# A change to a kernel

A Trainium2 kernel in raw Bass. Each change is traced through the code before it is run; then its result is given, and at the end why.

## The inputs

The reference program's inputs, by name, type and shape:

~~~text
L0_attn_x: float32 [4, 1024, 256]
L0_attn_Wq: float32 [256, 256]
L0_attn_bq: float32 [256]
L0_attn_Wk: float32 [256, 64]
L0_attn_bk: float32 [64]
L0_attn_Wv: float32 [256, 64]
L0_attn_bv: float32 [64]
L0_attn_Wc: float32 [64, 64]
L0_attn_We: float32 [64, 64]
L0_attn_Wo: float32 [256, 256]
L0_attn_bo: float32 [256]
L0_attn_gamma: float32 [256]
L0_attn_beta: float32 [256]
L0_ffn_W_r: float32 [256, 256]
L0_ffn_W_k: float32 [256, 256]
L0_ffn_W_v: float32 [256, 256]
L0_ffn_mu_r: float32 [256]
L0_ffn_mu_k: float32 [256]
~~~

## The kernel

This version passes the check below. Parts that the changes do not touch are left out, as marked.

~~~python
from contextlib import ExitStack
import numpy as np
import concourse.bass as bass
from concourse import mybir
P = 128
ALU = mybir.AluOpType
ACT = mybir.ActivationFunctionType
F32 = mybir.dt.float32
F32R = mybir.dt.float32r
AX_X = mybir.AxisListType.X
LN_EPS = 1e-5
DEN_EPS = 1e-6
def build(nc, x, wq, bq, wk, bk, wv, bv, wc, we, wo, bo, gamma, beta, w_r, w_k, w_v, mu_r, mu_k, out):
    NB, S, D = x.shape
    NC = S // P
    KD = D // P
    G, HD = 4, 16
    KV = G * HD
    HALF = P // 2
    T = NB * P
    XBUF, SLOTS = 3, 6
    assert D == 256 and NB == 4 and KV == wk.shape[1] and NC >= 4
    def chunk_at(dram, n):
        return dram[:, n * P:(n + 1) * P, :].rearrange("b t d -> t b d")
    with ExitStack() as ctx:
        def sb(name, *shape):
            return ctx.enter_context(nc.sbuf_tensor(name, [P, *shape], F32))
        def pair(name, *shape):
            return [sb(f"{name}{i}", *shape) for i in range(2)]
        def sem(name):
            return ctx.enter_context(nc.semaphore(name))
        def bank(name, *shape):
            return ctx.enter_context(nc.psum_tensor(name, [P, *shape], F32))
        def flat(t):
            names = "abcd"[:len(t.shape) - 1]
            return t[:] if len(names) == 1 else t[:].rearrange(f"p {' '.join(names)} -> p ({' '.join(names)})")
        def view(t, start, *shape):
            part = flat(t)[:, start:start + int(np.prod(shape))]
            names = "abcd"[:len(shape)]
            return part.rearrange(f"p ({' '.join(names)}) -> p {' '.join(names)}", **dict(zip(names, shape)))
        ps_z = bank("ps_z", G, 512)
        ps_y = bank("ps_y", 512)
        x0, x1, x2 = bank("ps_x0", 512), bank("ps_x1", 512), bank("ps_x2", 512)
        z0, z1, z2, z3 = (ps_z[:, g, :] for g in range(G))
        ident = sb("ident", P)
# ... lines 46 to 53 left out
        wcT, cewe = sb("wcT", 64), sb("cewe", KV)
        wkv_sb, bkv_bc = sb("wkv_sb", KD, 2 * KV), sb("bkv_bc", 2 * KV)
        bq_col, neg_bq, bq_1 = sb("bq_col", 2), sb("neg_bq", 2), sb("bq_1", 2)
        gamma_bc, beta_bc, bo_bc = sb("gamma_bc", D), sb("beta_bc", D), sb("bo_bc", D)
        mu_r_col, mu_k_col = sb("mu_r_col", KD), sb("mu_k_col", KD)
        wq_sb, wo_sb = sb("wq_sb", KD, 2, P), sb("wo_sb", 2, D)
        wrT, wkT, wvT = sb("wrT", KD, D), sb("wkT", KD, D), sb("wvT", KD, D)
        x_in = [sb(f"x_in{i}", NB, D) for i in range(XBUF)]
        a_tok, abo_tok, xb_tok = pair("a_tok", NB, D), pair("abo_tok", NB, D), pair("xb_tok", NB, D)
        x2_tok = [sb(f"x2_tok{i}", NB, D) for i in range(3)]
        stats0, mv0, rstd0, neg_mean0, nbias0 = sb("stats0", NB, 6), sb("mv0", NB, 2), sb("rstd0", NB), sb("neg_mean0", NB), sb("nbias0", NB)
        aT = sb("aT", KD, T)
        eq, qf = sb("eq", 2, T), pair("qf", 2, T)
        kb, ek, kf = sb("kb", NB, KV), sb("ek", NB, KV), sb("kf", NB, G, 2, HD)
        v_half, v_pad = sb("v_half", NB, 2, KV), pair("v_pad", NB, 2, G, 2, HD)
        kfT = pair("kfT", 2 * NB, 2, HALF)
        ksum = pair("ksum", NB, P)
        prod = sb("prod", 2, T)
        rden, rden_bc = sb("rden", P), pair("rden_bc", NB, 2, P)
        tail = pair("tail", NB, 2, HD)
        state = sb("state", SLOTS, NB, 2, HD)
        probs = pair("probs", G, 2 * P)
        oT = pair("oT", 2, NB, P)
        ka_p, wv_p = ([ctx.enter_context(nc.sbuf_tensor(f"{name}_{part}", [P, *shape], F32R)) for part in ("high", "low")]
                      for name, shape in (("ka", (2, T)), ("wv", (KD, D))))
        s_kd = sem("kf_doubled")
        wr_p = [ctx.enter_context(nc.sbuf_tensor(f"wr_{part}", [P, *(KD, D)], F32R)) for part in ("high", "low")]
        wr_split = sem("wr_split")
        xr_p = [ctx.enter_context(nc.sbuf_tensor(f"xr_{part}", [P, KD, T], F32R)) for part in ("high", "low")]
        s_xrh, s_xrl = sem("xr_high"), sem("xr_low")
        s_kah, s_kal, wv_split = sem("kact_high"), sem("kact_low"), sem("wv_split")
        y_tok, z_tok = sb("y_tok", NB, D), sb("z_tok", NB, D)
        stats1, mv1, rstd1 = sb("stats1", NB, 6), sb("mv1", NB, 2), sb("rstd1", NB)
        neg_mean1, nbias1 = sb("neg_mean1", NB), sb("nbias1", NB)
        s_nb1, s_n1 = sem("nbias1_ready"), sem("y_scaled")
        stats2, mv2, rstd2, neg_mean2, nbias2 = sb("stats2", NB, 6), sb("mv2", NB, 2), sb("rstd2", NB), sb("neg_mean2", NB), sb("nbias2", NB)
        zT, dz = sb("zT", KD, NB, P + 1), sb("dz", KD, NB, P)
        xk, xr = sb("xk", KD, NB, P), sb("xr", KD, NB, P)
# ... lines 92 to 100 left out
        prep_ps, prep_sb, ffn_w_ps, ffn_w_sb = sem("prep_ps"), sem("prep_sb"), sem("ffn_weights_ps"), sem("ffn_weights_ready")
        s_st0, s_rs0, s_nb0, s_a, s_xb, s_ab = (
            sem("stats0_done"), sem("rstd0_done"), sem("nbias0_ready"), sem("a_ready"), sem("xbeta_ready"), sem("abo_ready"))
        s_aT_ps, s_aT, s_q_ps, s_nq, s_eq, s_qf = (
            sem("aT_ps"), sem("aT_ready"), sem("q_ps"), sem("negq"), sem("expq"), sem("qf_ready"))
# ... lines 106 to 109 left out
        s_prod, s_den_ps, s_rden, s_rb_ps, s_rb = (
            sem("prod_ready"), sem("den_ps"), sem("rden_ready"), sem("rdenbc_ps"), sem("rdenbc_ready"))
# ... lines 112 to 115 left out
        s_zT_ps, s_zcar, s_zT, s_dz, s_xk, s_xr = (
            sem("zT_ps"), sem("zshift_ready"), sem("zT_ready"), sem("dz_ready"), sem("xk_ready"), sem("xr_ready"))
        s_last, s_den = sem("last_out_ready"), sem("den_ready")
        s_k_ps, s_rl, s_ka, s_r_ps, s_th, s_v_ps, s_gt, s_out = (
            sem("k_ps"), sem("relu_ready"), sem("kact_ready"), sem("r_ps"), sem("tanh_ready"), sem("v_ps"),
            sem("gated_ready"), sem("out_ready"))
        LAST = NC - 1
        FIRST = LAST - 2
        block = ctx.enter_context(nc.Block())
        kv_loads = [(wk_in[:], wk.rearrange("(k p) n -> p k n", p=P)), (wv_in[:], wv.rearrange("(k p) n -> p k n", p=P))]
        c_loads = [(wc_in[0:64, :], wc), (we_in[0:64, :], we)]
        bias_loads = [(bkv_col[0:64, 0:1], bk.rearrange("(n o) -> n o", o=1)),
                      (bkv_col[0:64, 1:2], bv.rearrange("(n o) -> n o", o=1))]
        q_loads = [(wq_in[:], wq.rearrange("(k p) n -> p k n", p=P))]
# ... lines 130 to 136 left out
        KV_IN, C_IN, BIAS_IN, Q_IN, FFN_IN, ROWS_IN = (
# ... lines 138 to 141 left out
            def load(n):
                if n >= XBUF:
                    sp.wait_ge(s_xb, n - XBUF + 1)
                    sp.wait_ge(s_a, 4 * (n - XBUF) + 4)
                sp.dma_start(x_in[n % XBUF][:], chunk_at(x, n)).then_inc(x_loaded[n % XBUF], 16)
# ... lines 147 to 175 left out
        def _(pool):
            PL = nc.gpsimd
            links = [0]
            def link(ins):
                links[0] += 1
                ins.then_inc(pool_link, 1)
                pool.wait_ge(pool_link, links[0])
            def rstd(dst, mv, done, value):
                PL.tensor_tensor(dst[:], mv[:, :, 1], ln_eps[:], ALU.add).then_inc(done, 1)
                pool.wait_ge(done, value)
                PL.tensor_tensor(dst[:], dst[:], neg_half[:], ALU.pow).then_inc(done, 1)
            def scale_and_bias(n, mv, neg_mean, dst, nbias, stats_done, done, bias_done):
                pool.wait_ge(stats_done, 8 * n + 8)
                PL.tensor_tensor(neg_mean[:], mv[:, :, 0], neg_one[:], ALU.mult).then_inc(bias_done, 1)
                rstd(dst, mv, done, 2 * n + 1)
                pool.wait_ge(done, 2 * n + 2)
                pool.wait_ge(bias_done, 2 * n + 1)
                PL.tensor_tensor(nbias[:], neg_mean[:], dst[:], ALU.mult).then_inc(bias_done, 1)
            def norm_x(n):
                if n >= 1:
                    pool.wait_ge(s_a, 4 * n)
                scale_and_bias(n, mv0, neg_mean0, rstd0, nbias0, s_st0, s_rs0, s_nb0)
            def first_norm(m):
                pool.wait_ge(s_st1, 8 * m + 8)
                if m >= 1:
                    pool.wait_ge(s_x2, 4 * m)
                rstd(rstd1, mv1, s_rs1, 2 * m + 1)
# ... lines 203 to 211 left out
            def second_norm(m):
                if m >= 1:
                    pool.wait_ge(s_z, 4 * m)
                scale_and_bias(m, mv2, neg_mean2, rstd2, nbias2, s_st2, s_rs2, s_nb2)
            def add_bo(n):
                pool.wait_ge(s_a, 4 * n + 4)
                if n >= 2:
                    pool.wait_ge(s_y, 2 * n - 2)
                PL.tensor_tensor(abo_tok[n % 2][:], a_tok[n % 2][:], bo_bc[:].unsqueeze(1).to_broadcast([P, NB, D]),
                                 ALU.add).then_inc(s_ab, 1)
            def add_beta(n):
                if n >= 2:
                    pool.wait_ge(s_x2, 4 * n - 4)
                pool.wait_ge(x_loaded[n % XBUF], x_value(n))
                PL.tensor_tensor(xb_tok[n % 2][:], x_in[n % XBUF][:], beta_bc[:].unsqueeze(1).to_broadcast([P, NB, D]),
                                 ALU.add).then_inc(s_xb, 1)
            def denominator_terms(n):
                pool.wait_ge(s_ks, 4 * n + 4)
                pool.wait_ge(s_qf, 2 * n + 2)
                if n >= 1:
                    pool.wait_ge(s_den_ps, n)
                PL.tensor_tensor(prod[:], qf[n % 2][:], flat(ksum[n % 2]).unsqueeze(1).to_broadcast([P, 2, T]),
                                 ALU.mult).then_inc(s_prod, 1)
            def token_difference(m):
                for k in range(KD):
                    pool.wait_ge(s_zT, 2 * m + k + 1)
                    if m >= 1:
                        pool.wait_ge(s_xr, 2 * m - 1 + k)
                    PL.tensor_tensor(dz[:, k], zT[:, k, :, 1:P + 1], zT[:, k, :, 0:P], ALU.subtract).then_inc(s_dz, 1)
            def finish(m):
                for i in range(2):
                    pool.wait_ge(s_gt, 2 * m + i + 1)
                    if m >= 1:
                        pool.wait_ge(out_stored[i], 16 * m)
                    PL.tensor_tensor(out_tok[:, 2 * i:2 * i + 2, :], tanh_r[:, i].rearrange("p (b d) -> p b d", b=2),
                                     x2_tok[m % 3][:, 2 * i:2 * i + 2, :], ALU.add).then_inc(s_out, 1)
            def low_parts(parts, whole, high, value, done):
                for k in range(KD):
                    pool.wait_ge(high, value + k + 1)
                    PL.tensor_tensor(flat(parts[1])[:, k * T:(k + 1) * T], whole(k),
                                     flat(parts[0])[:, k * T:(k + 1) * T].bitcast(F32), ALU.subtract).then_inc(done, 1)
            def step(c):
                n, m, f = c + 1, c - 1, c - 2
                if f >= 0:
                    token_difference(f)
                if n + 1 < NC:
                    norm_x(n + 1)
                if f >= 0:
                    add_bo(n)
                    first_norm(m)
                    add_beta(n)
                    denominator_terms(n)
                    second_norm(m)
                else:
                    if m >= 0:
                        scale_and_bias(m, mv1, neg_mean1, rstd1, nbias1, s_st1, s_rs1, s_nb1)
                        scale_residual(m)
                    else:
                        pool.wait_ge(s_kf, 2 * n + 2)
                    add_bo(n)
                    if m < 0:
                        add_beta(n)
                        pool.wait_ge(wr_split, 1)
                        PL.tensor_tensor(wr_p[1][:], wrT[:], wr_p[0][:].bitcast(F32), ALU.subtract).then_inc(wr_split, 1)
                    denominator_terms(n)
                    if m >= 0:
                        second_norm(m)
                        add_beta(n)
                    else:
                        pool.wait_ge(wv_split, 1)
                        PL.tensor_tensor(wv_p[1][:], wvT[:], wv_p[0][:].bitcast(F32), ALU.subtract).then_inc(wv_split, 1)
                if f >= 0:
                    finish(f)
            def low_xr(m):
                pool.wait_ge(s_r_ps, 2 * m)
                low_parts(xr_p, lambda k: xr[:, k].rearrange("p b t -> p (b t)"), s_xrh, 2 * (m - FIRST), s_xrl)
            def low_ka(m):
                pool.wait_ge(s_v_ps, 2 * m)
                low_parts(ka_p, lambda k: k_act[:, k, :], s_kah, 2 * m, s_kal)
            def finale(c):
                m, f = c - 1, c - 2
                token_difference(f)
                first_norm(m)
                low_xr(f)
                second_norm(m)
                low_ka(f)
                first_norm(c)
                token_difference(m)
                low_xr(m)
                second_norm(c)
# ... lines 302 to 345 left out
        def _(pe):
# ... lines 347 to 355 left out
            def keys_values(n):
                pe.wait_ge(s_aT, 2 * n + 2)
                for b in range(NB):
                    for k in range(KD):
                        last = mm(x0[:, b * P:(b + 1) * P], aT[:, k, b * P:(b + 1) * P], wkv_sb[:, k, :],
                                  start=(k == 0), stop=(k == KD - 1))
                last.then_inc(s_kv_ps, 1)
            def queries(n, a, bk_):
                for k in range(KD):
                    last = mm(bk_[:, :], wq_sb[:, k, a, :], aT[:, k, :], start=(k == 0), stop=(k == KD - 1))
                last.then_inc(s_q_ps, 1)
            def mix_r_parts(m, i, bk_):
                pe.wait_ge(s_xrh, 2 * (m - FIRST) + 2)
                for b in (2 * i, 2 * i + 1):
                    out = bk_[:, (b % 2) * D:(b % 2 + 1) * D]
                    for k in range(KD):
                        for part in range(2):
                            mm(out, xr_p[0][:, k, b * P:(b + 1) * P], wr_p[part][:, k, :], start=(k == 0 and part == 0), stop=False)
                    if b == 0:
                        pe.wait_ge(s_xrl, 2 * (m - FIRST) + 2)
                    for k in range(KD):
                        last = mm(out, xr_p[1][:, k, b * P:(b + 1) * P], wr_p[0][:, k, :], start=False, stop=(k == KD - 1))
                last.then_inc(s_r_ps, 1)
            def keys_transposed(n):
                pe.wait_ge(s_kf, 2 * n + 2)
                if n >= 1:
                    pe.wait_ge(s_kd, n)
                for b in range(NB):
                    last = tr(x2[:, b * P:(b + 1) * P], kf[:, b, :, :, :], ident[:])
                last.then_inc(s_kT_ps, 1)
# ... lines 386 to 394 left out
            def denominators(n):
                pe.wait_ge(s_prod, n + 1)
                for a in range(2):
                    for b in range(NB):
                        last = mm(x0[32 * b:32 * b + 32, 0:P], head_cols[:, a, :], prod[:, a, b * P:(b + 1) * P],
                                  start=(a == 0), stop=(a == 1), skip_group_check=True)
                last.then_inc(s_den_ps, 1)
# ... lines 402 to 409 left out
            def scores(c, b):
                if b == 0:
                    pe.wait_ge(s_kT, 2 * c + 2)
                    pe.wait_ge(s_qf, 2 * c + 2)
                    if c:
                        pe.wait_ge(s_pr, 8 * c)
                elif b == 1 and c < LAST:
                    pe.wait_ge(s_rb, c + 1)
                else:
                    pe.wait_ge(s_pr, 8 * c + 2 * b)
                for u in range(2):
                    for g in range(G):
                        rows, t0 = slice(32 * g, 32 * g + 32), b * P + HALF * u
                        last = mm(ps_z[:, g, u * P:(u + 1) * P], kfT[c % 2][rows, 2 * b + u, :, :],
                                  qf[c % 2][rows, :, t0:t0 + HALF], start=True, stop=True, skip_group_check=True)
                        if u and g % 2:
                            last.then_inc(s_sc, 1)
            def outputs(c, b):
                if b == 0:
                    pe.wait_ge(s_vp, 4 * c + 4)
                    pe.wait_ge(s_state, 4 * c + 3)
                if c or b:
                    pe.wait_ge(s_oT, 4 * c + b)
                off = (b % 2) * 2 * P
                for u in range(2):
                    slot, t0 = (2 * c + u) % SLOTS, b * P + HALF * u
                    for g in range(G):
                        rows = slice(32 * g, 32 * g + 32)
                        mm(ps_y[rows, off + u * P:off + (u + 1) * P], state[rows, slot, b, :, :],
                           qf[c % 2][rows, :, t0:t0 + HALF], start=(u == 0), stop=False, skip_group_check=True)
                pe.wait_ge(s_pr, 8 * c + 2 * b + 2)
                for u in range(2):
                    for g in range(G):
                        last = mm(ps_y[32 * g:32 * g + 32, off + u * P:off + (u + 1) * P], v_pad[c % 2][:, b, u, g, :, :],
                                  probs[b % 2][:, g, u * P:(u + 1) * P], start=False, stop=True, skip_group_check=True)
                last.then_inc(s_o, 1)
            def out_projection(m, i, bk_):
                for b in (2 * i, 2 * i + 1):
                    pe.wait_ge(s_oT, 4 * m + b + 1)
                    for a in range(2):
                        last = mm(bk_[:, (b % 2) * D:(b % 2 + 1) * D], oT[m % 2][:, a, b, :], wo_sb[:, a, :],
                                  start=(a == 0), stop=(a == 1))
                last.then_inc(s_y_ps, 1)
            def transpose_z(m, bk0, bk1):
                for b in range(NB):
                    pe.wait_ge(s_z, 4 * m + b + 1)
                    for k, bk_ in ((0, bk0), (1, bk1)):
                        last = tr(bk_[:, b * P:(b + 1) * P], z_tok[:, b, k * P:(k + 1) * P], ident[:])
                        if b == NB - 1:
                            last.then_inc(s_zT_ps, 1)
            def mix_k(m, n, bk_):
                for k in range(KD):
                    pe.wait_ge(s_xk, 2 * m + k + 1)
                    last = mm(bk_[:, :], wkT[:, k, n * P:(n + 1) * P], xk[:, k, :, :], start=(k == 0), stop=(k == KD - 1))
                last.then_inc(s_k_ps, 1)
            def mix_r(m, i, bk_):
                pe.wait_ge(s_xr, 2 * m + 2)
                for b in (2 * i, 2 * i + 1):
                    for k in range(KD):
                        last = mm(bk_[:, (b % 2) * D:(b % 2 + 1) * D], xr[:, k, b, :], wrT[:, k, :],
                                  start=(k == 0), stop=(k == KD - 1))
                last.then_inc(s_r_ps, 1)
            def mix_v_parts(m, i, bk_):
                pe.wait_ge(s_kah, 2 * m + 2)
# ... lines 474 to 483 left out
            def ffn_weight(i, bk_):
                for k in range(KD):
                    for n in range(KD):
                        last = tr(bk_[:, (k * KD + n) * P:(k * KD + n + 1) * P], ffn_in[i][:, n, k * P:(k + 1) * P], ident[:])
                last.then_inc(ffn_w_ps, 1)
            def step(c):
# ... lines 490 to 499 left out
                if m >= 0:
                    if f >= 0:
                        pe.wait_ge(s_zT, 2 * f + 2)
                    else:
                        pe.wait_ge(ffn_w_sb, 3)
                    out_projection(m, 0, x1)
                    pe.wait_ge(s_aT, 2 * n + 1)
                    out_projection(m, 1, x2)
                scores(c, 1)
                if m < 0:
                    pe.wait_ge(ffn_w_in, FFN_IN)
                    pe.wait_ge(s_qf, 2)
                    ffn_weight(0, x1)
                keys_values(n)
                if f >= 0:
                    pe.wait_ge(s_y, 2 * m + 1)
                    mix_r(f, 0, x1)
                    pe.wait_ge(s_y, 2 * m + 2)
                    mix_r(f, 1, x2)
                outputs(c, 0)
                scores(c, 2)
                pe.wait_ge(s_kv, 2 * n + 2)
                queries(n, 0, x0)
                if f >= 0:
                    pe.wait_ge(s_th, 2 * f + 1)
                elif m >= 0:
                    pe.wait_ge(s_y, 2 * m + 1)
                else:
                    pe.wait_ge(ffn_w_sb, 1)
                queries(n, 1, x1)
                outputs(c, 1)
                if f >= 0:
                    pe.wait_ge(s_th, 2 * f + 2)
                elif m >= 0:
                    pe.wait_ge(s_y, 2 * m + 2)
                keys_transposed(n)
                state_increments(n)
                scores(c, 3)
                pe.wait_ge(s_qf, 2 * n + 2)
                if f >= 0:
                    mix_k(f, 0, x1)
                    pe.wait_ge(s_tail, n + 1)
                    mix_k(f, 1, x0)
                elif m < 0:
                    ffn_weight(1, x1)
                outputs(c, 2)
                if f >= 0:
                    pe.wait_ge(s_rl, 2 * f + 2)
                else:
                    pe.wait_ge(s_tail, n + 1)
                    if m < 0:
                        pe.wait_ge(ffn_w_sb, 2)
                        ffn_weight(2, x1)
                if f >= 0:
# ... lines 554 to 625 left out
            def keep_busy(count):
                for _ in range(count):
                    mm(z3[:, 0:P], ident[:], ident[:], start=True, stop=True)
# ... lines 629 to 677 left out
        def _(act):
            AC = nc.scalar
            def copy(dst, src, **kw):
                return AC.activation(dst, src, ACT.Copy, **kw)
            def a_out(n, k):
                if n >= 1:
                    act.wait_ge(s_q_ps, 2 * n)
                act.wait_ge(s_aT_ps, 2 * n + k + 1)
                copy(aT[:, k, :], (x2, x0)[k][:, :]).then_inc(s_aT, 1)
            def keys(n):
                act.wait_ge(s_kv, 2 * n + 1)
                if n >= 1:
                    act.wait_ge(s_kf, 2 * n)
                AC.activation(ek[:], kb[:], ACT.Exp).then_inc(s_ek, 1)
                act.wait_ge(s_kv, 2 * n + 2)
                copy(v_half[0:HALF, :, 0, :], v_half[0:HALF, :, 1, :]).then_inc(s_vh, 1)
            def queries(n, a, bk_):
                act.wait_ge(s_q_ps, 2 * n + a + 1)
                if n >= 1:
                    act.wait_ge(s_qf, 2 * n - 1 + a)
                AC.activation(eq[:, a, :], bk_[:, :], ACT.Relu, bias=neg_bq[:, a:a + 1], scale=-1.0).then_inc(s_nq, 1)
                act.wait_ge(s_nq, 2 * n + a + 1)
                AC.activation(eq[:, a, :], eq[:, a, :], ACT.Exp, scale=-1.0).then_inc(s_eq, 1)
            def values(n):
                act.wait_ge(s_kv, 2 * n + 2)
                if n >= 2:
                    act.wait_ge(s_o, 4 * n - 4)
                for j in range(2):
                    for u in range(2):
                        copy(v_pad[n % 2][HALF * j:HALF * j + HALF, :, u, :, j, :],
                             v_half[HALF * u:HALF * u + HALF, :, 1, :].rearrange("p b (g d) -> p b g d", d=HD)
                             ).then_inc(s_vp, 1)
            def double_keys(n):
                act.wait_ge(s_kf, 2 * n + 2)
                copy(kf[:, :, :, 1, :], kf[:, :, :, 0, :]).then_inc(s_kd, 1)
            def state_blocks(n):
                act.wait_ge(s_tail, n + 1)
                for u in range(2):
                    for j in range(2):
                        copy(state[:, (2 * n + 1 + u) % SLOTS, :, j, :], tail[n % 2][:, :, u, :],
                             scale=row_mask[:, j:j + 1]).then_inc(s_state, 1)
            def keys_transposed(n):
                act.wait_ge(s_ks, 4 * n + 4)
                if n >= 2:
                    act.wait_ge(s_sc, 8 * n - 8)
                for j in range(2):
                    copy(kfT[n % 2][:, :, j, :], x2[:, :].rearrange("p (r s) -> p r s", s=HALF),
                         scale=row_mask[:, j:j + 1]).then_inc(s_kT, 1)
            def reciprocals(n):
                act.wait_ge(s_rb_ps, n + 1)
                if n >= 2:
                    act.wait_ge(s_oT, 4 * n - 4)
                copy(rden_bc[n % 2][:].rearrange("p b a t -> p b (a t)"), ps_z[:, :, 0:2 * P]).then_inc(s_rb, 1)
            def normalise_x(n):
                act.wait_ge(x_loaded[n % XBUF], x_value(n))
                act.wait_ge(s_nb0, 2 * n + 2)
                if n >= 2:
                    act.wait_ge(s_aT_ps, 2 * n - 2)
                    act.wait_ge(s_ab, n - 1)
                for b in range(NB):
                    AC.activation(a_tok[n % 2][:, b, :], x_in[n % XBUF][:, b, :], ACT.Identity, bias=nbias0[:, b:b + 1],
                                  scale=rstd0[:, b:b + 1]).then_inc(s_a, 1)
            def normalise_y(m):
                act.wait_ge(s_nb1, 2 * m + 2)
                for b in range(NB):
                    AC.activation(y_tok[:, b, :], y_tok[:, b, :], ACT.Identity, bias=nbias1[:, b:b + 1],
                                  scale=rstd1[:, b:b + 1]).then_inc(s_n1, 1)
            def normalise_z(m):
                act.wait_ge(s_nb2, 2 * m + 2)
                if m >= 1:
                    act.wait_ge(s_zT_ps, 2 * m)
                for b in range(NB):
                    AC.activation(z_tok[:, b, :], x2_tok[m % 3][:, b, :], ACT.Identity, bias=nbias2[:, b:b + 1],
                                  scale=rstd2[:, b:b + 1]).then_inc(s_z, 1)
            def shift_z(m, bk0, bk1):
                if m >= 1:
                    act.wait_ge(s_xr, 2 * m)
                copy(zT[:, :, :, 0], zT[:, :, :, P]).then_inc(s_zcar, 1)
                act.wait_ge(s_zcar, m + 1)
                for k, bk_ in ((0, bk0), (1, bk1)):
                    act.wait_ge(s_zT_ps, 2 * m + k + 1)
                    copy(zT[:, k, :, 1:P + 1], bk_[:, :].rearrange("p (b t) -> p b t", b=NB)).then_inc(s_zT, 1)
            def channel_k(m, n, bk_, parts=False):
                act.wait_ge(s_k_ps, 2 * m + n + 1)
                if m >= 1:
                    act.wait_ge(s_v_ps, 2 * m)
                AC.activation(k_act[:, n, :], bk_[:, :], ACT.Relu).then_inc(s_rl, 1)
                act.wait_ge(s_rl, 2 * m + n + 1)
                AC.activation(k_act[:, n, :], k_act[:, n, :], ACT.Square).then_inc(s_ka, 1)
                if parts:
                    act.wait_ge(s_ka, 2 * m + n + 1)
                    copy(ka_p[0][:, n, :], k_act[:, n, :]).then_inc(s_kah, 1)
            def gate_r(m, i, bk_):
                act.wait_ge(s_r_ps, 2 * m + i + 1)
                if m >= 1:
                    act.wait_ge(s_out, 2 * m - 1 + i)
                AC.activation(tanh_r[:, i, :], bk_[:, :], ACT.Tanh, scale=0.5).then_inc(s_th, 1)
            def high_part(parts, whole, ready, value, done, ks=range(KD)):
                for k in ks:
                    act.wait_ge(ready, value + k + 1)
                    copy(flat(parts[0])[:, k * T:(k + 1) * T], whole(k)).then_inc(done, 1)
            def step(c):
                n, m, f = c + 1, c - 1, c - 2
                if f >= 0:
                    shift_z(f, x0, x1)
                a_out(n, 0)
                reciprocals(c)
                a_out(n, 1)
                if c == 0:
                    act.wait_ge(ffn_w_ps, 1)
                    copy(flat(wrT), x1[:, :]).then_inc(ffn_w_sb, 1)
                if n + 1 < NC:
                    normalise_x(n + 1)
                keys(n)
                if f >= 0:
                    gate_r(f, 0, x1)
                if c == 1:
                    normalise_y(m)
                double_keys(n)
                if c == 0:
                    act.wait_ge(ffn_w_sb, 1)
                    copy(flat(wr_p[0]), flat(wrT)).then_inc(wr_split, 1)
                if f >= 0:
                    gate_r(f, 1, x2)
                queries(n, 0, x0)
                queries(n, 1, x1)
                values(n)
                state_blocks(n)
                if c == 0:
                    act.wait_ge(ffn_w_ps, 2)
                    copy(flat(wkT), x1[:, :]).then_inc(ffn_w_sb, 1)
                if f >= 0:
                    channel_k(f, 0, x1, True)
                    channel_k(f, 1, x0, True)
                if c == 0:
                    act.wait_ge(ffn_w_ps, 3)
                    copy(flat(wvT), x1[:, :], scale=0.5).then_inc(ffn_w_sb, 1)
                    act.wait_ge(ffn_w_sb, 3)
                    copy(flat(wv_p[0]), flat(wvT)).then_inc(wv_split, 1)
                keys_transposed(n)
                if m >= 0:
                    normalise_z(m)
            def high_xr(m):
                act.wait_ge(s_r_ps, 2 * m)
                high_part(xr_p, lambda k: xr[:, k].rearrange("p b t -> p (b t)"), s_xr, 2 * m, s_xrh)
            def finale(c):
                m, f = c - 1, c - 2
                act.wait_ge(s_rb_ps, c + 1)
                act.wait_ge(s_oT, 4 * c - 4)
                for b, bk_ in ((0, ps_y), (1, x2), (2, x0), (3, x1)):
                    copy(rden_bc[c % 2][:, b].rearrange("p a t -> p (a t)"), bk_[:, 0:2 * P]).then_inc(s_rb, 1)
                shift_z(f, x0, x1)
                high_xr(f)
                channel_k(f, 0, z0, True)
                channel_k(f, 1, z1, True)
                gate_r(f, 0, z2)
                gate_r(f, 1, z3)
                normalise_z(m)
                shift_z(m, x0, x2)
# ... lines 837 to 883 left out
        def _(dve):
            V = nc.vector
            def row_stats(src, stats, done, value, rows):
                for b in rows:
                    V.bn_stats(stats[:, b, :], src[:, b, :]).then_inc(done, 1)
            def row_means(stats, mv, done, value):
                dve.wait_ge(done, value + NB)
                V.memset(wait_carrier[:], 0.0)
                for b in range(NB):
                    V.bn_aggr(mv[:, b, :], stats[:, b, :]).then_inc(done, 1)
            def norm_x(n):
                dve.wait_ge(x_loaded[n % XBUF], x_value(n))
                if n >= 1:
                    dve.wait_ge(s_nb0, 2 * n)
                row_stats(x_in[n % XBUF], stats0, s_st0, 8 * n, range(NB))
                row_means(stats0, mv0, s_st0, 8 * n)
            def keys_values(n):
                dve.wait_ge(s_kv_ps, n + 1)
                if n >= 1:
                    dve.wait_ge(s_vp, 4 * n)
                    dve.wait_ge(s_dS_ps, n)
                kv = x0[:, :].rearrange("p (b n) -> p b n", b=NB)
                bias = bkv_bc[:].unsqueeze(1).to_broadcast([P, NB, 2 * KV])
                V.tensor_tensor(kb[:], kv[:, :, 0:KV], bias[:, :, 0:KV], ALU.add).then_inc(s_kv, 1)
                V.tensor_tensor(v_half[:, :, 1, :], kv[:, :, KV:2 * KV], bias[:, :, KV:2 * KV], ALU.add).then_inc(s_kv, 1)
# ... lines 909 to 916 left out
            def queries(n, a, bk_):
                dve.wait_ge(s_eq, 2 * n + a + 1)
                V.scalar_tensor_tensor(out=qf[n % 2][:, a, :], in0=bk_[:, :], scalar=bq_1[:, a:a + 1],
                                       in1=eq[:, a, :], op0=ALU.add, op1=ALU.max).then_inc(s_qf, 1)
# ... lines 921 to 928 left out
            def states(n):
                dve.wait_ge(s_dS_ps, n + 1)
                V.tensor_tensor(tail[n % 2][:], x0[:, 0:NB * 2 * HD].rearrange("p (b u d) -> p b u d", b=NB, u=2),
                                tail[(n - 1) % 2][:, :, 1:2, :].to_broadcast([P, NB, 2, HD]), ALU.add).then_inc(s_tail, 1)
# ... lines 933 to 939 left out
            def prepare_denominators():
                dve.wait_ge(s_ks, 4)
                dve.wait_ge(s_qf, 2)
                V.tensor_tensor(prod[:], qf[0][:], flat(ksum[0]).unsqueeze(1).to_broadcast([P, 2, T]),
                                ALU.mult).then_inc(s_prod, 1)
            def mask(c, b):
                if c or b >= 2:
                    dve.wait_ge(s_o, 4 * c + b - 1)
                dve.wait_ge(s_sc, 8 * c + 2 * b + 2)
                V.tensor_tensor(probs[b % 2][:].rearrange("p g (r s) -> p g r s", s=HALF),
                                ps_z[:, :, 0:2 * P].rearrange("p g (r s) -> p g r s", s=HALF),
                                causal[:].unsqueeze(1).unsqueeze(1).to_broadcast([P, G, 4, HALF]),
                                ALU.mult).then_inc(s_pr, 2)
            def divide(c, b):
                dve.wait_ge(s_o, 4 * c + b + 1)
                if b == 0:
                    dve.wait_ge(s_rb, c + 1)
                    if c >= 2:
                        dve.wait_ge(s_y_ps, 2 * c - 2)
                elif c == LAST:
                    dve.wait_ge(s_rb, c + b + 1)
                off = (b % 2) * 2 * P
                V.tensor_tensor(oT[c % 2][:, :, b, :].rearrange("p a (u s) -> p a u s", u=2),
                                ps_y[:, off:off + 2 * P].rearrange("p (u a s) -> p a u s", u=2, a=2),
                                rden_bc[c % 2][:, b, :, :].rearrange("p a (u s) -> p a u s", u=2), ALU.mult).then_inc(s_oT, 1)
            def add_residual(m, i, bk_):
                if i == 0:
                    dve.wait_ge(s_ab, m + 1)
                    if m >= 1:
                        dve.wait_ge(s_x2, 4 * m)
                        dve.wait_ge(s_rs1, 2 * m)
                dve.wait_ge(s_y_ps, 2 * m + i + 1)
                V.tensor_tensor(y_tok[:, 2 * i:2 * i + 2, :], bk_[:, :].rearrange("p (b d) -> p b d", b=2),
                                abo_tok[m % 2][:, 2 * i:2 * i + 2, :], ALU.add).then_inc(s_y, 1)
                dve.wait_ge(s_y, 2 * m + i + 1)
                row_stats(y_tok, stats1, s_st1, 8 * m, (2 * i, 2 * i + 1))
                if i == 1:
                    row_means(stats1, mv1, s_st1, 8 * m)
            def centre(m):
                dve.wait_ge(s_st1, 8 * m + 8)
                for b in range(NB):
                    V.scalar_tensor_tensor(out=y_tok[:, b, :], in0=y_tok[:, b, :], scalar=mv1[:, b, 0:1], in1=gamma_bc[:],
                                           op0=ALU.subtract, op1=ALU.mult).then_inc(s_t, 1)
            def second_residual(m):
                dve.wait_ge(s_rs1, 2 * m + 2)
                dve.wait_ge(s_xb, m + 1)
                if m >= 3:
                    dve.wait_ge(s_out, 2 * m - 4)
                    dve.wait_ge(s_z, 4 * m - 8)
                for b in range(NB):
                    dve.wait_ge(s_t, 4 * m + b + 1)
                    V.scalar_tensor_tensor(out=x2_tok[m % 3][:, b, :], in0=y_tok[:, b, :], scalar=rstd1[:, b:b + 1],
                                           in1=xb_tok[m % 2][:, b, :], op0=ALU.mult, op1=ALU.add).then_inc(s_x2, 1)
# ... lines 993 to 999 left out
            def token_shift(m, k, dst, mu, done, read):
                if m >= 1:
                    dve.wait_ge(read, 2 * m)
                dve.wait_ge(s_dz, 2 * m + k + 1)
                V.scalar_tensor_tensor(out=dst[:, k], in0=dz[:, k], scalar=mu[:, k:k + 1],
                                       in1=zT[:, k, :, 0:P], op0=ALU.mult, op1=ALU.add).then_inc(done, 1)
            def token_difference(m):
                for k in range(KD):
                    dve.wait_ge(s_zT, 2 * m + k + 1)
                    V.tensor_tensor(dz[:, k], zT[:, k, :, 1:P + 1], zT[:, k, :, 0:P], ALU.subtract).then_inc(s_dz, 1)
            for_k, for_r = (xk, mu_k_col, s_xk, s_k_ps), (xr, mu_r_col, s_xr, s_r_ps)
            def gate(m, i, bk_):
                dve.wait_ge(s_th, 2 * m + i + 1)
                dve.wait_ge(s_v_ps, 2 * m + i + 1)
                V.scalar_tensor_tensor(out=tanh_r[:, i, :], in0=tanh_r[:, i, :], scalar=1.0, in1=bk_[:, :],
                                       op0=ALU.add, op1=ALU.mult).then_inc(s_gt, 1)
            def step(c):
# ... lines 1017 to 1030 left out
                keys_values(n)
                centre(m)
                key_features(n)
                second_residual(m)
                divide(c, 0)
                mask(c, 2)
                queries(n, 0, x0)
                token_shift(f, 0, *for_k)
                token_shift(f, 1, *for_k)
                queries(n, 1, x1)
                divide(c, 1)
                states(n)
                key_sums(n)
                second_stats(m)
                mask(c, 3)
                divide(c, 2)
# ... lines 1047 to 1052 left out
            def low_part(m, n):
                dve.wait_ge(s_kah, 2 * m + n + 1)
                if m >= 1:
                    dve.wait_ge(s_v_ps, 2 * m)
                V.tensor_tensor(ka_p[1][:, n, :], k_act[:, n, :], ka_p[0][:, n, :].bitcast(F32), ALU.subtract).then_inc(s_kal, 1)
# ... lines 1058 to 1135 left out
            def norm_x_scale(n):
                dve.wait_ge(s_st0, 8 * n + 8)
                dve.wait_ge(s_rs0, 2 * n + 2)
                for b in range(NB):
                    V.tensor_scalar(a_tok[n % 2][:, b, :], x_in[n][:, b, :], mv0[:, b, 0:1], rstd0[:, b:b + 1], ALU.subtract,
                                    ALU.mult).then_inc(s_a, 1)
# ... lines 1142 to 1160 left out
_INS = ['L0_attn_x', 'L0_attn_Wq', 'L0_attn_bq', 'L0_attn_Wk', 'L0_attn_bk', 'L0_attn_Wv', 'L0_attn_bv', 'L0_attn_Wc',
        'L0_attn_We', 'L0_attn_Wo', 'L0_attn_bo', 'L0_attn_gamma', 'L0_attn_beta', 'L0_ffn_W_r', 'L0_ffn_W_k',
        'L0_ffn_W_v', 'L0_ffn_mu_r', 'L0_ffn_mu_k']
def kernel(**inputs):
# ... lines 1165 to 1170 left out
    for name in _INS:
        a = _np.ascontiguousarray(inputs[name])
        arrays[f"in_{name}_dram"] = a
        args.append(nc.dram_tensor(f"in_{name}_dram", a.shape, _mybir.dt.from_np(a.dtype), kind="ExternalInput").ap())
    args.append(nc.dram_tensor("out_dram", inputs['L0_attn_x'].shape, _mybir.dt.float32, kind="ExternalOutput").ap())
# ... lines 1176 to 1179 left out
~~~

## The check

Each version is built for the chip and then run in the instruction-level simulator with its race detector on. The run must end, and the outputs must be finite and agree with the reference within bounds. A version can fail by a data race, a semaphore race, a deadlock, NaN or inf, wrong values, a read of memory that it has not written, or a refusal by the build. The simulator fills memory that was never written with NaN and refuses most reads of bytes that still belong to an earlier tile.

## Change 1, to the kernel above

~~~diff
--- before.py
+++ after.py
@@ -57,7 +57,7 @@
         gamma_bc, beta_bc, bo_bc = sb("gamma_bc", D), sb("beta_bc", D), sb("bo_bc", D)
         mu_r_col, mu_k_col = sb("mu_r_col", KD), sb("mu_k_col", KD)
         wq_sb, wo_sb = sb("wq_sb", KD, 2, P), sb("wo_sb", 2, D)
-        wrT, wkT, wvT = sb("wrT", KD, D), sb("wkT", KD, D), sb("wvT", KD, D)
+        wkT = sb("wkT", KD, D)
         x_in = [sb(f"x_in{i}", NB, D) for i in range(XBUF)]
         a_tok, abo_tok, xb_tok = pair("a_tok", NB, D), pair("abo_tok", NB, D), pair("xb_tok", NB, D)
         x2_tok = [sb(f"x2_tok{i}", NB, D) for i in range(3)]
@@ -68,7 +68,7 @@
         v_half, v_pad = sb("v_half", NB, 2, KV), pair("v_pad", NB, 2, G, 2, HD)
         kfT = pair("kfT", 2 * NB, 2, HALF)
         ksum = pair("ksum", NB, P)
-        prod = sb("prod", 2, T)
+        prod = eq
         rden, rden_bc = sb("rden", P), pair("rden_bc", NB, 2, P)
         tail = pair("tail", NB, 2, HD)
         state = sb("state", SLOTS, NB, 2, HD)
@@ -77,12 +77,17 @@
         ka_p, wv_p = ([ctx.enter_context(nc.sbuf_tensor(f"{name}_{part}", [P, *shape], F32R)) for part in ("high", "low")]
                       for name, shape in (("ka", (2, T)), ("wv", (KD, D))))
         s_kd = sem("kf_doubled")
-        wr_p = [ctx.enter_context(nc.sbuf_tensor(f"wr_{part}", [P, *(KD, D)], F32R)) for part in ("high", "low")]
-        wr_split = sem("wr_split")
-        xr_p = [ctx.enter_context(nc.sbuf_tensor(f"xr_{part}", [P, KD, T], F32R)) for part in ("high", "low")]
-        s_xrh, s_xrl = sem("xr_high"), sem("xr_low")
+        wq_p, wr_p, wk_p = ([ctx.enter_context(nc.sbuf_tensor(f"{name}_{part}", [P, *shape], F32R)) for part in ("high", "low")]
+                               for name, shape in (("wq", (KD, 2, P)), ("wr", (KD, D)), ("wk", (KD, D))))
+        wq_split, wr_split, wk_split = sem("wq_split"), sem("wr_split"), sem("wk_split")
+        aT_p, shift_p = ([ctx.enter_context(nc.sbuf_tensor(f"{name}_{part}", [P, KD, T], F32R)) for part in ("high", "low")]
+                         for name in ("aT", "shift"))
+        xr_p = xk_p = shift_p
+        s_aTh, s_aTl, s_xrh, s_xrl, s_xkh, s_xkl = (
+            sem("aT_high"), sem("aT_low"), sem("xr_high"), sem("xr_low"), sem("xk_high"), sem("xk_low"))
         s_kah, s_kal, wv_split = sem("kact_high"), sem("kact_low"), sem("wv_split")
-        y_tok, z_tok = sb("y_tok", NB, D), sb("z_tok", NB, D)
+        y_tok, z_tok = sb("y_tok", NB, D), a_tok
+        wrT, wvT = view(y_tok, 0, KD, D), view(y_tok, KD * D, KD, D)
         stats1, mv1, rstd1 = sb("stats1", NB, 6), sb("mv1", NB, 2), sb("rstd1", NB)
         neg_mean1, nbias1 = sb("neg_mean1", NB), sb("nbias1", NB)
         s_nb1, s_n1 = sem("nbias1_ready"), sem("y_scaled")
@@ -120,7 +125,6 @@
             sem("k_ps"), sem("relu_ready"), sem("kact_ready"), sem("r_ps"), sem("tanh_ready"), sem("v_ps"),
             sem("gated_ready"), sem("out_ready"))
         LAST = NC - 1
-        FIRST = LAST - 2
         block = ctx.enter_context(nc.Block())
         kv_loads = [(wk_in[:], wk.rearrange("(k p) n -> p k n", p=P)), (wv_in[:], wv.rearrange("(k p) n -> p k n", p=P))]
         c_loads = [(wc_in[0:64, :], wc), (we_in[0:64, :], we)]
@@ -257,9 +261,17 @@
                 if n + 1 < NC:
                     norm_x(n + 1)
                 if f >= 0:
+                    if f >= 1:
+                        pool.wait_ge(s_k_ps, 2 * f)
+                    low_parts(xr_p, lambda k: xr[:, k].rearrange("p b t -> p (b t)"), s_xrh, 2 * f, s_xrl)
+                    first_norm(m)
                     add_bo(n)
-                    first_norm(m)
+                    if f >= 1:
+                        pool.wait_ge(s_q_ps, 2 * n)
+                    low_parts(aT_p, lambda k: aT[:, k, :], s_aTh, 2 * n - 6, s_aTl)
                     add_beta(n)
+                    pool.wait_ge(s_r_ps, 2 * f + 2)
+                    low_parts(xk_p, lambda k: xk[:, k].rearrange("p b t -> p (b t)"), s_xkh, 2 * f, s_xkl)
                     denominator_terms(n)
                     second_norm(m)
                 else:
@@ -271,6 +283,8 @@
                     add_bo(n)
                     if m < 0:
                         add_beta(n)
+                        pool.wait_ge(wq_split, 1)
+                        PL.tensor_tensor(wq_p[1][:], wq_sb[:], wq_p[0][:].bitcast(F32), ALU.subtract).then_inc(wq_split, 1)
                         pool.wait_ge(wr_split, 1)
                         PL.tensor_tensor(wr_p[1][:], wrT[:], wr_p[0][:].bitcast(F32), ALU.subtract).then_inc(wr_split, 1)
                     denominator_terms(n)
@@ -280,11 +294,13 @@
                     else:
                         pool.wait_ge(wv_split, 1)
                         PL.tensor_tensor(wv_p[1][:], wvT[:], wv_p[0][:].bitcast(F32), ALU.subtract).then_inc(wv_split, 1)
+                        pool.wait_ge(wk_split, 1)
+                        PL.tensor_tensor(wk_p[1][:], wkT[:], wk_p[0][:].bitcast(F32), ALU.subtract).then_inc(wk_split, 1)
                 if f >= 0:
                     finish(f)
             def low_xr(m):
                 pool.wait_ge(s_r_ps, 2 * m)
-                low_parts(xr_p, lambda k: xr[:, k].rearrange("p b t -> p (b t)"), s_xrh, 2 * (m - FIRST), s_xrl)
+                low_parts(xr_p, lambda k: xr[:, k].rearrange("p b t -> p (b t)"), s_xrh, 2 * m, s_xrl)
             def low_ka(m):
                 pool.wait_ge(s_v_ps, 2 * m)
                 low_parts(ka_p, lambda k: k_act[:, k, :], s_kah, 2 * m, s_kal)
@@ -292,6 +308,7 @@
                 m, f = c - 1, c - 2
                 token_difference(f)
                 first_norm(m)
+                pool.wait_ge(s_k_ps, 2 * f)
                 low_xr(f)
                 second_norm(m)
                 low_ka(f)
@@ -364,15 +381,34 @@
                 for k in range(KD):
                     last = mm(bk_[:, :], wq_sb[:, k, a, :], aT[:, k, :], start=(k == 0), stop=(k == KD - 1))
                 last.then_inc(s_q_ps, 1)
+            def query_parts(n, a, bk_):
+                pe.wait_ge(s_aTh, 2 * n - 4)
+                for k in range(KD):
+                    for part in range(2):
+                        mm(bk_[:, :], wq_p[part][:, k, a, :], aT_p[0][:, k, :], start=(k == 0 and part == 0), stop=False)
+                pe.wait_ge(s_aTl, 2 * n - 4)
+                for k in range(KD):
+                    last = mm(bk_[:, :], wq_p[0][:, k, a, :], aT_p[1][:, k, :], start=False, stop=(k == KD - 1))
+                last.then_inc(s_q_ps, 1)
+            def mix_k_parts(m, n, bk_):
+                cols = slice(n * P, (n + 1) * P)
+                for k in range(KD):
+                    pe.wait_ge(s_xkh, 2 * m + k + 1)
+                    for part in range(2):
+                        mm(bk_[:, :], wk_p[part][:, k, cols], xk_p[0][:, k, :], start=(k == 0 and part == 0), stop=False)
+                for k in range(KD):
+                    pe.wait_ge(s_xkl, 2 * m + k + 1)
+                    last = mm(bk_[:, :], wk_p[0][:, k, cols], xk_p[1][:, k, :], start=False, stop=(k == KD - 1))
+                last.then_inc(s_k_ps, 1)
             def mix_r_parts(m, i, bk_):
-                pe.wait_ge(s_xrh, 2 * (m - FIRST) + 2)
+                pe.wait_ge(s_xrh, 2 * m + 2)
                 for b in (2 * i, 2 * i + 1):
                     out = bk_[:, (b % 2) * D:(b % 2 + 1) * D]
                     for k in range(KD):
                         for part in range(2):
                             mm(out, xr_p[0][:, k, b * P:(b + 1) * P], wr_p[part][:, k, :], start=(k == 0 and part == 0), stop=False)
                     if b == 0:
-                        pe.wait_ge(s_xrl, 2 * (m - FIRST) + 2)
+                        pe.wait_ge(s_xrl, 2 * m + 2)
                     for k in range(KD):
                         last = mm(out, xr_p[1][:, k, b * P:(b + 1) * P], wr_p[0][:, k, :], start=False, stop=(k == KD - 1))
                 last.then_inc(s_r_ps, 1)
@@ -454,7 +490,7 @@
                 for b in range(NB):
                     pe.wait_ge(s_z, 4 * m + b + 1)
                     for k, bk_ in ((0, bk0), (1, bk1)):
-                        last = tr(bk_[:, b * P:(b + 1) * P], z_tok[:, b, k * P:(k + 1) * P], ident[:])
+                        last = tr(bk_[:, b * P:(b + 1) * P], z_tok[m % 2][:, b, k * P:(k + 1) * P], ident[:])
                         if b == NB - 1:
                             last.then_inc(s_zT_ps, 1)
             def mix_k(m, n, bk_):
@@ -513,20 +549,28 @@
                 keys_values(n)
                 if f >= 0:
                     pe.wait_ge(s_y, 2 * m + 1)
-                    mix_r(f, 0, x1)
+                    pe.wait_ge(wr_split, 2)
+                    mix_r_parts(f, 0, x1)
                     pe.wait_ge(s_y, 2 * m + 2)
-                    mix_r(f, 1, x2)
+                    mix_r_parts(f, 1, x2)
                 outputs(c, 0)
                 scores(c, 2)
                 pe.wait_ge(s_kv, 2 * n + 2)
-                queries(n, 0, x0)
+                if f >= 0:
+                    pe.wait_ge(wq_split, 2)
+                    query_parts(n, 0, x0)
+                else:
+                    queries(n, 0, x0)
                 if f >= 0:
                     pe.wait_ge(s_th, 2 * f + 1)
                 elif m >= 0:
                     pe.wait_ge(s_y, 2 * m + 1)
                 else:
                     pe.wait_ge(ffn_w_sb, 1)
-                queries(n, 1, x1)
+                if f >= 0:
+                    query_parts(n, 1, x1)
+                else:
+                    queries(n, 1, x1)
                 outputs(c, 1)
                 if f >= 0:
                     pe.wait_ge(s_th, 2 * f + 2)
@@ -537,9 +581,10 @@
                 scores(c, 3)
                 pe.wait_ge(s_qf, 2 * n + 2)
                 if f >= 0:
-                    mix_k(f, 0, x1)
+                    pe.wait_ge(wk_split, 2)
+                    mix_k_parts(f, 0, x1)
                     pe.wait_ge(s_tail, n + 1)
-                    mix_k(f, 1, x0)
+                    mix_k_parts(f, 1, x0)
                 elif m < 0:
                     ffn_weight(1, x1)
                 outputs(c, 2)
@@ -695,6 +740,7 @@
                 act.wait_ge(s_q_ps, 2 * n + a + 1)
                 if n >= 1:
                     act.wait_ge(s_qf, 2 * n - 1 + a)
+                    act.wait_ge(s_den_ps, n)
                 AC.activation(eq[:, a, :], bk_[:, :], ACT.Relu, bias=neg_bq[:, a:a + 1], scale=-1.0).then_inc(s_nq, 1)
                 act.wait_ge(s_nq, 2 * n + a + 1)
                 AC.activation(eq[:, a, :], eq[:, a, :], ACT.Exp, scale=-1.0).then_inc(s_eq, 1)
@@ -744,10 +790,11 @@
                                   scale=rstd1[:, b:b + 1]).then_inc(s_n1, 1)
             def normalise_z(m):
                 act.wait_ge(s_nb2, 2 * m + 2)
+                act.wait_ge(s_ab, min(m + 3, NC))
                 if m >= 1:
                     act.wait_ge(s_zT_ps, 2 * m)
                 for b in range(NB):
-                    AC.activation(z_tok[:, b, :], x2_tok[m % 3][:, b, :], ACT.Identity, bias=nbias2[:, b:b + 1],
+                    AC.activation(z_tok[m % 2][:, b, :], x2_tok[m % 3][:, b, :], ACT.Identity, bias=nbias2[:, b:b + 1],
                                   scale=rstd2[:, b:b + 1]).then_inc(s_z, 1)
             def shift_z(m, bk0, bk1):
                 if m >= 1:
@@ -783,9 +830,14 @@
                 a_out(n, 0)
                 reciprocals(c)
                 a_out(n, 1)
+                if f >= 0:
+                    if f >= 1:
+                        act.wait_ge(s_k_ps, 2 * f)
+                    high_part(xr_p, lambda k: xr[:, k].rearrange("p b t -> p (b t)"), s_xr, 2 * f, s_xrh)
+                    high_part(aT_p, lambda k: aT[:, k, :], s_aT, 2 * n, s_aTh)
                 if c == 0:
                     act.wait_ge(ffn_w_ps, 1)
-                    copy(flat(wrT), x1[:, :]).then_inc(ffn_w_sb, 1)
+                    copy(wrT[:].rearrange("p a b -> p (a b)"), x1[:, :]).then_inc(ffn_w_sb, 1)
                 if n + 1 < NC:
                     normalise_x(n + 1)
                 keys(n)
@@ -796,11 +848,17 @@
                 double_keys(n)
                 if c == 0:
                     act.wait_ge(ffn_w_sb, 1)
-                    copy(flat(wr_p[0]), flat(wrT)).then_inc(wr_split, 1)
+                    copy(flat(wq_p[0]), flat(wq_sb)).then_inc(wq_split, 1)
+                    copy(flat(wr_p[0]), wrT[:].rearrange("p a b -> p (a b)")).then_inc(wr_split, 1)
                 if f >= 0:
                     gate_r(f, 1, x2)
                 queries(n, 0, x0)
+                if f >= 0:
+                    act.wait_ge(s_r_ps, 2 * f + 2)
+                    high_part(xk_p, lambda k: xk[:, k].rearrange("p b t -> p (b t)"), s_xk, 2 * f, s_xkh, (0,))
                 queries(n, 1, x1)
+                if f >= 0:
+                    high_part(xk_p, lambda k: xk[:, k].rearrange("p b t -> p (b t)"), s_xk, 2 * f, s_xkh, (1,))
                 values(n)
                 state_blocks(n)
                 if c == 0:
@@ -811,10 +869,12 @@
                     channel_k(f, 1, x0, True)
                 if c == 0:
                     act.wait_ge(ffn_w_ps, 3)
-                    copy(flat(wvT), x1[:, :], scale=0.5).then_inc(ffn_w_sb, 1)
+                    copy(wvT[:].rearrange("p a b -> p (a b)"), x1[:, :], scale=0.5).then_inc(ffn_w_sb, 1)
                     act.wait_ge(ffn_w_sb, 3)
-                    copy(flat(wv_p[0]), flat(wvT)).then_inc(wv_split, 1)
+                    copy(flat(wv_p[0]), wvT[:].rearrange("p a b -> p (a b)")).then_inc(wv_split, 1)
                 keys_transposed(n)
+                if c == 0:
+                    copy(flat(wk_p[0]), flat(wkT)).then_inc(wk_split, 1)
                 if m >= 0:
                     normalise_z(m)
             def high_xr(m):
@@ -827,6 +887,7 @@
                 for b, bk_ in ((0, ps_y), (1, x2), (2, x0), (3, x1)):
                     copy(rden_bc[c % 2][:, b].rearrange("p a t -> p (a t)"), bk_[:, 0:2 * P]).then_inc(s_rb, 1)
                 shift_z(f, x0, x1)
+                act.wait_ge(s_k_ps, 2 * f)
                 high_xr(f)
                 channel_k(f, 0, z0, True)
                 channel_k(f, 1, z1, True)
@@ -964,6 +1025,9 @@
                                 rden_bc[c % 2][:, b, :, :].rearrange("p a (u s) -> p a u s", u=2), ALU.mult).then_inc(s_oT, 1)
             def add_residual(m, i, bk_):
                 if i == 0:
+                    if m == 0:
+                        dve.wait_ge(wr_split, 2)
+                        dve.wait_ge(wv_split, 2)
                     dve.wait_ge(s_ab, m + 1)
                     if m >= 1:
                         dve.wait_ge(s_x2, 4 * m)
@@ -1034,9 +1098,9 @@
                 second_residual(m)
                 divide(c, 0)
                 mask(c, 2)
-                queries(n, 0, x0)
                 token_shift(f, 0, *for_k)
                 token_shift(f, 1, *for_k)
+                queries(n, 0, x0)
                 queries(n, 1, x1)
                 divide(c, 1)
                 states(n)
~~~

### Trace

1. The hunks, in diff order.
- Allocation: `wrT, wvT` leave; `wkT` stays.
- `prod = eq`.
- New F32R pairs `wq_p`, `wk_p`, `aT_p`. `xr_p = xk_p = shift_p`. New semaphores `wq_split`, `wk_split`, `s_aTh/l`, `s_xkh/l`.
- `z_tok = a_tok` (a pair); `wrT, wvT` become views of the two halves of `y_tok`. `FIRST` leaves.
- Pool `step`: low parts of xr, aT and xk; `first_norm` before `add_bo`; low parts of wq and wk at c=0. `low_xr` counts from 2m. Pool `finale` gains a wait on `s_k_ps`.
- PE: `query_parts`, `mix_k_parts`, new counts in `mix_r_parts`, `z_tok[m % 2]`, calls replaced in `step`.
- ACT: wait on `s_den_ps` in `queries`, on `s_ab` in `normalise_z`; high parts in `step`; weight splits; a wait in `finale`.
- DVE: `add_residual` waits for both splits at m=0; `token_shift` for k moves before `queries(n, 0)`.

2. `prod = eq`. Can Pool overwrite eq while it is still needed, or ACT overwrite prod? `denominator_terms(n)` waits `s_qf >= 2n+2`, so both DVE reads of eq for chunk n are complete. ACT `queries(n, a)` writes eq after `act.wait_ge(s_den_ps, n)`, which means `denominators(n-1)` has finished reading. For n=0, `prepare_denominators` waits `s_qf` 2; ACT for n=1 then waits `s_den_ps` 1. Could that new wait hang ACT? In step c, n=c+1, so it needs `s_den_ps >= c+1`. ACT has by then passed `reciprocals(c)`, whose `s_rb_ps >= c+1` comes from the denominators by its name; the PE lines between are partly left out. The Pool write for n already waited `s_den_ps >= n`. Closed.

3. `wrT`/`wvT` in `y_tok`. Flat 0..511 is rows b=0,1, and 512..1023 is rows b=2,3; y_tok holds 4*256=1024 elements, so both fit. Writers: ACT at c=0, from x1. Readers: the ACT copies to `wr_p[0]`, `wv_p[0]` and the Pool subtracts, whose increments take `wr_split` and `wv_split` to 2. The first printed y_tok write is `add_residual(0, 0)`, which now waits both at 2. Pool reaches them in step 0: `denominator_terms(1)` lies between and needs only `s_ks` 8, `s_qf` 4 and `s_den_ps` 1, all from work of step 0 or earlier that does not need y. Any later reader of `wrT`? `mix_r` reads it, but the printed step now calls `mix_r_parts`; the ends of the finales are left out, although `low_xr(f)` and `low_xr(m)` show that the parts serve there. Lines 92 to 100, where staging may be defined, are left out.

4. `z_tok = a_tok`. `normalise_z(m)` in step c=m+1 writes buffer m%2, which holds a(m+2)=a(n). Is a(n) finished with? ACT has passed `a_out(n, 1)`, which waits `s_aT_ps >= 2n+2`, so the PE transposes are done. Pool's read is `add_bo(n)`, and the new wait is `s_ab >= m+3 = n+1`. At m=0, that is 3, met by `add_bo(2)` in step 1, before `second_norm(0)`. At m=LAST-1 and LAST the minimum gives NC, met by `add_bo(LAST)` in step LAST-1.
The other direction: `normalise_x(n+1)` in step c writes parity c, where z(f) lies. `shift_z(f)` earlier on ACT waited `s_zT_ps` up to 2f+2, so the PE has read it all. Closed both ways.

5. `shift_p` shared by xr and xk. In step f: ACT waits `s_k_ps >= 2f` before the high xr, so both `mix_k_parts(f-1)` groups are finished; Pool waits the same before low xr. Then PE `mix_r_parts` waits `s_xrh` and `s_xrl` at 2f+2. ACT and Pool both wait `s_r_ps >= 2f+2` before writing xk parts. f=0 has no earlier user. Middle, f=1: waits 2, then 4. Finale, f=LAST-2: `s_k_ps >= 2f` counts the steps 0..LAST-3, exactly those that call `mix_k_parts`. Counts `s_xrh` 2m now start at f=0, consistent with the removal of `FIRST`.

6. `aT_p` counts. With f=0, n=3: `s_aTh` becomes 2; Pool's base 2n-6=0 waits 1 and 2; PE waits 2n-4=2. With n=4: base 2, PE waits 4. Reuse: ACT's `a_out(n, 0)` waited `s_q_ps >= 2n`, which covers `query_parts(n-1)`; Pool waits it explicitly from f=1. Is aT itself overwritten before Pool reads it? `s_q_ps` 2n follows `s_aTl`, hence that read is complete.

7. Do the new waits form a cycle in a full step? ACT high xr needs `s_xr`, from DVE lines that are left out here but precede the printed tail. Pool low xr comes after `norm_x(n+1)` and feeds PE `mix_r_parts`. `first_norm(m)` needs `s_st1`, from out projections that PE issues before `mix_r_parts`. `add_bo(n)` needs `s_y` 2m+2, the same source. Low aT follows and releases `query_parts(n, 0)`.
`add_beta(n)` needs `s_x2 >= 4n-4 = 4m+4`; DVE `second_residual(m)` needs only `s_rs1`, `s_xb` and `s_t`, and it stands before `divide(c, 0)`. ACT between `queries(n, 0)` and `queries(n, 1)` needs `s_xk` 2f+1. DVE now does both k shifts before `queries(n, 0)`, so that is met. PE issues `query_parts(n, 1)` without needing xk. Pool's low xk k=1 waits on ACT after `queries(n, 1)`, which needs nothing later from Pool. `denominator_terms(n)` follows. No cycle found in the printed lines.

8. dz and zT under the moved shift. Pool's next dz write waits `s_zT`; ACT's `shift_z(f+1)` follows `channel_k(f)`, which waits `s_k_ps`, which follows `s_xkh` and thereby both xk shifts. xk itself is rewritten after `s_k_ps >= 2f`, past the high and low reads.

9. Weight splits. `wq_sb` is read by ACT at c=0 after `reciprocals(0)`, whose chain runs through `s_prod`, `s_qf` and `s_q_ps` to PE's use of `wq_sb`; it is written by then. `wk_p[0]` is copied after `ffn_w_sb >= 3` has covered the wkT copy. PE waits each split at 2. Subtractions run on Pool in SBUF only, as the Trainium skill requires for PSUM (the PSUM page: GpSimd cannot touch it).

10. PSUM groups. `mix_k_parts` and `query_parts` fill one 512-column bank with one start at k=0, part 0. `mix_r_parts` finishes each 256-column half before the next start clears the bank's bits, and no later write adds to the finished half; the PSUM page's rule on two open groups is not met.

11. Space: removed 4+4+4 KiB (weights, prod, z_tok), added 4+4+8 KiB, net +4 KiB per partition. The printed buffers plus plausible ones come near the roughly 208 KiB usable, but lines 46 to 53 and 92 to 100 hide the total, so it cannot be formed.

12. Weighing: no fault is established. The riskiest access is `normalise_z` writing into a_tok while Pool may still read it, closed by `act.wait_ge(s_ab, min(m + 3, NC))`. What remains is the hidden space total and hidden staging in y_tok. The forecast is a pass.

Verdict before the run: it passes the check (chance of passing: 77 in 100).

### Result

The version passed the check. It also gave the right result on a Trainium2 chip.

## Why change 1 passed

A near version deadlocked:

~~~text
DeadlockException: Deadlock detected!
simulate(): machine quiescent with 23 timeline(s) still parked — deadlock:
  core 0 I-1275: parked on SemWait { wait: SyncWait { sync_type: semaphore, id: 104, ant_name: Some("aT_high"), wait_mode: sem_ge_imm, wait_value: Some(4), wait_reg: None }, receive_overhead_ns: 29 }
  core 0 I-293: parked on SemWait { wait: SyncWait { sync_type: semaphore, id: 104, ant_name: Some("aT_high"), wait_mode: sem_ge_imm, wait_value: Some(3), wait_reg: None }, receive_overhead_ns: 35 }
[cut]
~~~

From that version to this one:

~~~diff
--- before.py
+++ after.py
@@ -269,5 +269,5 @@
                     if f >= 1:
                         pool.wait_ge(s_q_ps, 2 * n)
-                    low_parts(aT_p, lambda k: aT[:, k, :], s_aTh, 2 * n - 4, s_aTl)
+                    low_parts(aT_p, lambda k: aT[:, k, :], s_aTh, 2 * n - 6, s_aTl)
                     add_beta(n)
                     pool.wait_ge(s_r_ps, 2 * f + 2)
@@ -383,9 +383,9 @@
                 last.then_inc(s_q_ps, 1)
             def query_parts(n, a, bk_):
-                pe.wait_ge(s_aTh, 2 * n - 2)
+                pe.wait_ge(s_aTh, 2 * n - 4)
                 for k in range(KD):
                     for part in range(2):
                         mm(bk_[:, :], wq_p[part][:, k, a, :], aT_p[0][:, k, :], start=(k == 0 and part == 0), stop=False)
-                pe.wait_ge(s_aTl, 2 * n - 2)
+                pe.wait_ge(s_aTl, 2 * n - 4)
                 for k in range(KD):
                     last = mm(bk_[:, :], wq_p[0][:, k, a, :], aT_p[1][:, k, :], start=False, stop=(k == KD - 1))
~~~

The easiest place to break was the counts on the new `s_aTh` and `s_aTl`. ACT raises `s_aTh` only under `if f >= 0:`, in `high_part(aT_p, ..., s_aT, 2 * n, s_aTh)`, by KD = 2 per step. The first such step has f=0, n=3, so the semaphore stands at 2 there, 4 at n=4.

The passing lines count from that step. Pool's base `2 * n - 6` is 0 at n=3, so `low_parts` waits for 1 and 2; PE's `pe.wait_ge(s_aTh, 2 * n - 4)` waits for 2.

The near version used base `2 * n - 4`, so Pool's first wait at n=3 was 3, and PE's `2 * n - 2` was 4. Those are the two printed waits on `aT_high`: 3 (I-293, likely Pool) and 4 (I-1275, likely PE). Neither can be met. The next increments need ACT to pass `queries(n, 0, x0)`, whose wait of 7 on `s_q_ps` comes from the parked `query_parts`.

The rule comes from the code, and the message confirms it: a wait may ask for no more than the increments that can precede it, counted from the first trip that makes them.

The trace in hindsight. The forecast was right. Step 6 decided it: it counted `s_aTh` as 2 at n=3 with Pool waits 1 and 2 and PE wait 2, then base 2 and wait 4 at n=4, which a recount confirms. One phrase in step 7 is false: `second_residual(m)` does not need "only `s_rs1`, `s_xb` and `s_t`", because under `if m >= 3:` it also waits on `s_out` and `s_z`; both counts come from earlier steps, so the conclusion of step 7 stands.

Step 12 called `normalise_z` the riskiest access; that write is closed by the quoted wait on `s_ab`, but the near version broke at the counts of step 6.

Steps 2, 3, 7 and 9 rested partly on left-out PE or DVE lines, and step 11 could not form the space total. The pass settles that the build fits and that, in the simulator, the hidden staging and waits do no harm; the chip run separately gave the right result.

To carry over. When a semaphore's increments begin only at a later loop trip, work out the total after that first trip and compare it with every consumer's offset there, on each engine that waits.
